# Decoder layer with block-gathered attention, cross attention and low-rank expert feed-forward

A Trainium2 kernel in Tile, and a series of changes to it. Each change is traced through the code, then its result is given.

The first phase walks 128 units, one per key-value group, token block of 512 and query head. In each unit PE forms scores against gathered and new keys, ACT takes exponentials, DVE (for part of the first three units, ACT) scales them, DVE transposes 32x32 blocks, and DMAs, by default on the SP queue, rearrange them for the value matmuls. Query, output and encoder projections are built from seven products of matrix quarters, whose sums of quarters are formed mostly on Pool in single-slot `big` tiles tagged `wq`, `wo`, `tx` and `so`. Later phases compute the encoder's keys and values, cross attention, layer norms and the feed-forward part. `tc.manual_schedule` keeps the listed engines in code order, while tracked tile accesses supply the semaphore waits and slot releases.

## The inputs

The reference program's inputs, by name, type and shape:

~~~text
x: float32 [32, 64, 512]
ctx_4096: float32 [32, 64, 512]
L0_attn_freqs_cos: float32 [1, 64]
L0_attn_freqs_sin: float32 [1, 64]
L0_attn_wq: float32 [4096, 512]
L0_attn_wk: float32 [1024, 512]
L0_attn_wv: float32 [1024, 512]
L0_attn_wo: float32 [512, 4096]
L0_attn_k_cache: float32 [128, 32, 8, 128]
L0_attn_v_cache: float32 [128, 32, 8, 128]
L0_attn_block_idx: int32 [16]
L0_xattn_Wq: float32 [512, 4096]
L0_xattn_bq: float32 [4096]
L0_xattn_Wkv: float32 [512, 2048]
L0_xattn_bkv: float32 [2048]
L0_xattn_Wo: float32 [4096, 512]
L0_xattn_bo: float32 [512]
L0_ffn_W: float32 [512, 512]
L0_ffn_b: float32 [512]
L0_ffn_A: float32 [8, 512, 16]
L0_ffn_B: float32 [8, 16, 512]
L0_ffn_p_scores: float32 [8]
~~~

## The kernel

This version passes the check below. Parts that the changes do not touch are left out, as marked.

~~~python
import math
from contextlib import ExitStack
import concourse.bass as bass
import concourse.tile as tile
from concourse import mybir
from concourse.masks import make_identity
from concourse._compat import with_exitstack
F32 = mybir.dt.float32
I32 = mybir.dt.int32
AF = mybir.ActivationFunctionType
ALU = mybir.AluOpType
AX = mybir.AxisListType
PSUM = bass.MemoryType.PSUM
P = 128
DIM = 512
NH, NKV, HD = 32, 8, 128
REP = NH // NKV
NT = 2048
SEQ = 64
TB = 512
NTB = NT // TB
TPB = TB // P
NC = DIM // P
BLOCK, NBLK, TOPK = 32, 128, 16
NSEL = BLOCK * TOPK
NKEY = NSEL + SEQ
NKC = (NKEY + P - 1) // P
HALF = NKEY // 2
SQ = 32
NQD = P // SQ
NBK = NKEY // SQ
MOVES = (
# ... lines 33 to 35 left out
SHARED, NPC = 4, 9
NE, RANK = 8, 16
LN_EPS = 1e-5
NORM_EPS = 1e-6
CLAMP = 0.5
SCALE = 1.0 / math.sqrt(HD)
# ... lines 42 to 72 left out
):
    nc = tc.nc
    const = ctx.enter_context(tc.tile_pool(name="const", bufs=1))
    act = ctx.enter_context(tc.tile_pool(name="act", bufs=1))
    small = ctx.enter_context(tc.tile_pool(name="small", bufs=4))
    big = ctx.enter_context(tc.tile_pool(name="big", bufs=1))
    dram = ctx.enter_context(tc.tile_pool(name="dram", bufs=1, space=bass.MemoryType.DRAM))
    ident = const.tile([P, P], F32, name="ident")
    make_identity(nc, ident)
    bk = const.tile([P, NKV], F32, name="bk")
    bv = const.tile([P, NKV], F32, name="bv")
    acc = [act.tile([P, TPB, DIM], F32, tag=f"acc{b}", name=f"acc{b}") for b in range(NTB)]
    xT = []
    def token_room(b, name):
        return act.tile([P, NC, TB], F32, tag=f"xT{b % 2}", name=name)
    def load_features(dst, src, tb, queue=nc.sync):
        queue.dma_start(
            out=dst, in_=src[:, tb * TB : (tb + 1) * TB].rearrange("(c p) n -> p c n", p=P)
        )
    def rows(src, tb):
        return src[tb * TB : (tb + 1) * TB, :].rearrange("(j p) f -> p j f", p=P)
    psum = []
    special = {}
    def bank(shape, name, tag=None):
        if tag in special:
            v = special[tag]
            return v.rearrange("p (a b) -> p a b", a=shape[1])
        return psum[-1].tile(shape, F32, tag=tag or "ps", name=name)
    def transpose_rows(src, dst, j, name, tag=None, eng=None):
        pt = bank([P, NC, P], name, tag)
        for c in range(NC):
            nc.tensor.transpose(pt[:, c, :], src[:, c * P : (c + 1) * P], ident)
        eng = eng or (nc.vector.tensor_copy if j % 2 else nc.scalar.copy)
        eng(dst[:, :, j * P : (j + 1) * P], pt)
    def transpose_block(tb, name):
        for j in range(TPB):
            transpose_rows(acc[tb][:, j, :], xT[tb], j, f"{name}_{tb}_{j}")
    def layernorm(tb, name):
        for part in layernorm_parts(tb, name):
            part()
    def layernorm_parts(tb, name, by_act=False):
        a = acc[tb]
        rstd = small.tile([P, TPB], F32, tag="rstd", name=f"rstd_{name}_{tb}")
        mv = small.tile([P, TPB, 2], F32, tag="mv", name=f"mv_{name}_{tb}")
        def stats():
            for j in range(TPB):
                st = small.tile([P, 6], F32, tag="st", name=f"st_{name}_{tb}_{j}")
                nc.vector.bn_stats(st, a[:, j, :])
                nc.vector.bn_aggr(mv[:, j, :], st)
            nc.vector.tensor_scalar_add(rstd, mv[:, :, 1], LN_EPS)
            nc.scalar.activation(rstd, rstd, AF.Sqrt)
        def scale():
            nc.vector.reciprocal(rstd, rstd)
            for j in range(TPB):
                nc.vector.tensor_scalar(
                    a[:, j, :], a[:, j, :], mv[:, j, 0:1], rstd[:, j : j + 1],
                    ALU.subtract, ALU.mult,
                )
        def scale_by_act():
            nc.vector.reciprocal(rstd, rstd)
            shift = small.tile([P, TPB], F32, tag="shift", name=f"shift_{name}_{tb}")
            nc.vector.scalar_tensor_tensor(shift, mv[:, :, 0], -1.0, rstd, ALU.mult, ALU.mult)
            for j in range(TPB):
                nc.scalar.activation(
                    a[:, j, :], a[:, j, :], AF.Identity, bias=shift[:, j : j + 1],
                    scale=rstd[:, j : j + 1],
                )
        return stats, scale_by_act if by_act else scale
    def layernorm_tile(tb, j, name):
        a = acc[tb][:, j, :]
        st = small.tile([P, 6], F32, tag="st", name=f"st_{name}_{tb}_{j}")
        nc.vector.bn_stats(st, a)
        mv = small.tile([P, 2], F32, tag="mv1", name=f"mv_{name}_{tb}_{j}")
        nc.vector.bn_aggr(mv, st)
        rstd = small.tile([P, 1], F32, tag="rstd1", name=f"rstd_{name}_{tb}_{j}")
# ... lines 148 to 151 left out
    HF = DIM // 2
    def quarter(i, j):
        return slice(2 * i, 2 * i + 2), slice(j * HF, (j + 1) * HF)
    def left_sums(eng, a11, a12, a21, a22, s):
        eng.tensor_tensor(s[3], a11, a21, ALU.subtract)
        eng.tensor_tensor(s[1], a21, a22, ALU.add)
        eng.tensor_tensor(s[2], s[1], a11, ALU.subtract)
        eng.tensor_tensor(s[4], a12, s[2], ALU.subtract)
    def right_sums(eng, b11, b12, b21, b22, t):
        eng.tensor_tensor(t[3], b22, b12, ALU.subtract)
        eng.tensor_tensor(t[1], b12, b11, ALU.subtract)
        eng.tensor_tensor(t[2], b22, t[1], ALU.subtract)
        eng.tensor_tensor(t[4], b21, t[2], ALU.subtract)
    def load_quarter(dst, src, i, j, queue=nc.sync):
        r = slice(i * HF, (i + 1) * HF)
        queue.dma_start(
            out=dst, in_=src[r, j * HF : (j + 1) * HF].rearrange("(c p) n -> p c n", p=P)
        )
    def operands(pre, name):
        return {i: big.tile([P, 2, HF], F32, tag=f"{pre}{i}", name=f"{name}_{i}")
                for i in range(1, 8)}
    def load_left(src, name, eng):
        w = operands("wq", name)
        s21 = w[5]
        for dst, (k, m) in ((w[1], (0, 0)), (w[2], (1, 0)), (w[4], (1, 1)), (s21, (0, 1))):
            load_quarter(dst, src, k, m)
        left_sums(eng, w[1], w[2], s21, w[4], {1: w[5], 2: w[6], 3: w[7], 4: w[3]})
        return w
    def load_right(src, name, eng, queue=nc.sync, first=None):
        w = first or load_right_first(src, name, queue)
        for i in range(3, 8):
            w[i] = big.tile([P, 2, HF], F32, tag=f"wo{i}", name=f"{name}_{i}")
        b12 = w[5]
        for dst, (k, n) in ((w[3], (1, 1)), (b12, (0, 1))):
            load_quarter(dst, src, k, n, queue)
        right_sums(eng, w[1], b12, w[2], w[3], {1: w[5], 2: w[6], 3: w[7], 4: w[4]})
        return w
    def load_right_first(src, name, queue=nc.sync):
        w = {i: big.tile([P, 2, HF], F32, tag=f"wo{i}", name=f"{name}_{i}") for i in (1, 2)}
        for i in (1, 2):
            load_quarter(w[i], src, i - 1, 0, queue)
        return w
    def token_sums(src, name, eng, pool=big, tag="tx"):
        b = {(i, j): src[:, quarter(i, j)[0], quarter(i, j)[1]]
             for i in range(2) for j in range(2)}
        t = {i: pool.tile([P, 2, HF], F32, tag=f"{tag}{i}", name=f"{name}_{i}")
             for i in range(1, 5)}
        right_sums(eng, b[0, 0], b[0, 1], b[1, 0], b[1, 1], t)
        return {1: b[0, 0], 2: b[1, 0], 3: b[1, 1], 4: t[4], 5: t[1], 6: t[2], 7: t[3]}
    def output_tiles(name):
        return [big.tile([P, 2, TB], F32, tag=f"oT{j}", name=f"{name}_{j}") for j in range(2)]
    def output_sums(o, name):
        a = {(i, j): o[j][:, :, i * HF : (i + 1) * HF] for i in range(2) for j in range(2)}
        t = {i: big.tile([P, 2, HF], F32, tag=f"so{i}", name=f"{name}_{i}") for i in range(1, 5)}
        sub = ALU.subtract
        nc.gpsimd.tensor_tensor(t[1], a[1, 0], a[1, 1], ALU.add)
        nc.gpsimd.tensor_tensor(t[2], t[1], a[0, 0], sub)
        nc.gpsimd.tensor_tensor(t[3], a[0, 0], a[1, 0], sub)
        nc.gpsimd.tensor_tensor(t[4], a[0, 1], t[2], sub)
        return {1: a[0, 0], 2: a[0, 1], 3: t[4], 4: a[1, 1], 5: t[1], 6: t[2], 7: t[3]}
    class Product:
        def __init__(self, left, right, name, tags):
            self.left, self.right, self.name, self.tags = left, right, name, tags
            self.banks = {}
            self.reads = []
        def read(self):
            while self.reads:
                self.reads.pop(0)()
        def mul(self, b, i, first=False):
            if first:
                self.banks[b] = bank([P, 2, HF], f"{self.name}{b}", self.tags[b])
# ... lines 223 to 230 left out
    class Queries(Product):
        def __init__(self, left, right, qT, name, tags, bias=None):
            super().__init__(left, right, name, tags)
            self.c = {(i, j): qT[:, quarter(i, j)[0], quarter(i, j)[1]]
                      for i in range(2) for j in range(2)}
            self.bias = bias
            self.early = False
        def final(self, y, i, j):
            c = self.c[i, j]
            if self.bias is None:
                nc.vector.tensor_tensor(c, y, c, ALU.add)
                return
            for m in range(2):
                nc.vector.scalar_tensor_tensor(
                    c[:, m, :], y[:, m, :], self.bias[2 * i + m], c[:, m, :], ALU.add, ALU.add
                )
# ... lines 247 to 279 left out
    class Projection(Product):
        def __init__(self, left, right, tb, name, tags):
            super().__init__(left, right, name, tags)
            self.acc = acc[tb]
            self.c = {(i, j): acc[tb][:, quarter(i, j)[0], quarter(i, j)[1]]
                      for i in range(2) for j in range(2)}
        def add(self, y, i, j):
            c = self.c[i, j]
            self.reads.append(lambda: nc.vector.tensor_tensor(c, y, c, ALU.add))
        def step(self, i):
# ... lines 290 to 305 left out
            elif i == 5:
                self.add(self.mul("z", 5, True), 1, 1)
            elif i == 3:
                self.add(self.mul("z", 3), 0, 1)
    class KeysValues(Product):
        def __init__(self, left, right, c, bias, name, tags):
            super().__init__(left, right, name, tags)
            self.c, self.bias = c, bias
        def mul(self, b, i, first=False):
            if first:
                self.banks[b] = bank([P, 2, HF], f"{self.name}{b}", self.tags[b])
            o, w, t = self.banks[b], self.left[i], self.right[i]
            for k in range(2):
                nc.tensor.matmul(
                    o[:, 0, :], w[:, k, :HD], t[:, k, :], start=(first and k == 0),
                    stop=False, skip_group_check=True,
                )
# ... lines 323 to 329 left out
        def copy(self, dst, src, i):
            nc.scalar.activation(dst[:, 0, :], src[:, 0, :], AF.Identity, bias=self.bias[i])
            nc.scalar.copy(dst[:, 1, :], src[:, 1, :])
        def add(self, dst, a, b):
            self.reads.append(lambda: nc.vector.tensor_tensor(dst, a, b, ALU.add))
        def step(self, i):
            c = self.c
            assert not self.reads
            if i == 1:
                x = self.mul("x", 1, True)
                self.copy(c[0, 1], x, 0)
                self.copy(c[1, 0], x, 1)
            elif i == 2:
                self.copy(c[0, 0], self.mul("x", 2), 0)
            elif i == 6:
                y = self.mul("y", 6, True)
                self.add(c[0, 1], y, c[0, 1])
            elif i == 5:
                self.z = self.mul("z", 5, True)
            elif i == 7:
                y = self.mul("y", 7)
                self.add(c[1, 1], y, c[1, 0])
                self.add(c[1, 1], self.z, c[1, 1])
            elif i == 4:
                y = self.mul("y", 4)
                self.add(c[1, 0], y, c[1, 0])
            elif i == 3:
                z = self.mul("z", 3)
                self.add(c[0, 1], z, c[0, 1])
    kv_all = [[dram.tile([P, 2, 2, HF], F32, name=f"kv{g}_{tb}") for tb in range(NTB)]
              for g in range(NKV)]
    KV_ORDER = (1, 6, 5, 7, 2, 4, 3)
# ... lines 362 to 375 left out
    def keys_values(gp, tb, tiles, tags):
        c = {(i, j): tiles[i][:, j, :, :] for i in range(2) for j in range(2)}
        bias = [bk[:, 2 * gp + i : 2 * gp + i + 1] for i in range(2)]
        return KeysValues(kvw[gp], encR[tb], c, bias, f"kv{gp}_{tb}", tags)
    def store_kv(gp, tb, tiles):
        for i in range(2):
            nc.sync.dma_start(out=kv_all[2 * gp + i][tb], in_=tiles[i])
    kvw, encT, encR = {}, {}, {}
    later = []
    with ExitStack() as ph:
        kv = ph.enter_context(tc.tile_pool(name="kv", bufs=2))
        kc = ph.enter_context(tc.tile_pool(name="kc", bufs=1))
        psum.append(ph.enter_context(tc.tile_pool(name="sps", bufs=1, space=PSUM)))
        sc = ph.enter_context(tc.tile_pool(name="sc", bufs=2, space=PSUM))
        sb = ph.enter_context(tc.tile_pool(name="sa", bufs=2))
        begin = ExitStack()
        begin.enter_context(tc.manual_schedule(engines={
            mybir.EngineType.PE, mybir.EngineType.DVE, mybir.EngineType.Pool,
            mybir.EngineType.Activation, mybir.EngineType.SP,
        }))
        NKT = NSEL // P
        blk = kc.tile([P, NKT], I32, name="blk")
        nc.sync.dma_start(out=blk, in_=block_idx)
        xTs = {0: token_room(0, "xT0")}
        wq0 = operands("wq", "wq0")
        q = {(i, j): xTs[0][:, quarter(i, j)[0], quarter(i, j)[1]]
             for i in range(2) for j in range(2)}
        cs = kc.tile([P, HD // 2], F32, name="cs")
        sn = kc.tile([P, HD // 2], F32, name="sn")
        cs2 = kc.tile([P, 1], F32, name="cs2")
        sn2 = kc.tile([P, 1], F32, name="sn2")
        for i, k in ((0, 1), (1, 2)):
            load_quarter(q[i, 0], xT_in, i, 0)
            load_quarter(wq0[k], wqT[:, : REP * HD], i, 0, nc.scalar)
        for dst, src in ((cs, cos.partition_broadcast(P)), (sn, sin.partition_broadcast(P)),
                         (cs2, cos2), (sn2, sin2)):
            nc.sync.dma_start(out=dst, in_=src)
        special["s0"] = sc.tile([P, 2, 512], F32, tag="sc", name="startbank")[:, 0, :]
        for _ in range(8):
            nc.tensor.matmul(special["s0"][:, :P], ident, ident, start=True, stop=True)
        off_i = kc.tile([P, 1], I32, name="off_i")
        for i in range(P // BLOCK):
# ... lines 418 to 421 left out
        off = kc.tile([P, 1], F32, name="off")
        nc.vector.tensor_copy(off, off_i)
        nc.vector.tensor_scalar(off, off, float(NKV), None, ALU.mult)
        blk_f = kc.tile([P, NKT], F32, name="blk_f")
        nc.vector.tensor_copy(blk_f, blk)
        row_f = kc.tile([P, NKT], F32, name="row_f")
        nc.vector.tensor_scalar(row_f, blk_f, float(BLOCK * NKV), off, ALU.mult, ALU.add)
        k_rows = k_cache.rearrange("n (h d) -> (n h) d", d=HD)
        v_rows = v_cache.rearrange("n (h d) -> (n h) d", d=HD)
        rows_cur, kn_cur, kr_cur, wkv_cur, kTs, vs = {}, {}, {}, {}, {}, {}
        def load_group(g, queue=nc.scalar):
            ws = []
            for tag, src in (("wk", wkT), ("wv", wvT)):
                w = kv.tile([P, NC, HD], F32, tag=tag, name=f"{tag}{g}", bufs=1)
                queue.dma_start(
                    out=w, in_=src[:, g * HD : (g + 1) * HD].rearrange("(c p) n -> p c n", p=P)
                )
                ws.append(w)
            wkv_cur[g] = ws
        def gather(g, dst, src, t):
            nc.gpsimd.indirect_dma_start(
                out=dst[:, t, :], out_offset=None, in_=src,
                in_offset=bass.IndirectOffsetOnAxis(ap=rows_cur[g][:, t : t + 1], axis=0),
            )
        def gather_keys(g, t):
            if t == 0:
                rows_cur[g] = kv.tile([P, NKT], I32, tag="row", name=f"row{g}")
                kn_cur[g] = kv.tile([P, NKT, HD], F32, tag="kn", name=f"kn{g}", bufs=1)
                kr_cur[g] = kv.tile([P, NKT, HD], F32, tag="kr", name=f"kr{g}", bufs=1)
                vs[g] = kv.tile([P, NKC, HD], F32, tag="v", name=f"v{g}")
            if g == 0:
                if t == 0:
                    nc.vector.tensor_scalar(rows_cur[g], row_f, 0.0, None, ALU.add)
            else:
                nc.vector.tensor_scalar(
                    rows_cur[g][:, t : t + 1], row_f[:, t : t + 1], float(g), None, ALU.add
                )
            gather(g, kn_cur[g], k_rows, t)
        def gather_values(g, t):
            gather(g, vs[g], v_rows, t)
        def rotate(g, t0=0, t1=NKT):
            kn = kn_cur[g][:, t0:t1, :].rearrange("p t (d two) -> p t d two", two=2)
            k4 = kr_cur[g][:, t0:t1, :].rearrange("p t (d two) -> p t d two", two=2)
            shape = [P, t1 - t0, HD // 2]
            c3 = cs[:, None, :].to_broadcast(shape)
            s3 = sn[:, None, :].to_broadcast(shape)
            tmp = kv.tile(shape, F32, tag="tmp", name=f"kt{g}_{t0}", bufs=1)
            tmq = kv.tile(shape, F32, tag="tmq", name=f"kq{g}_{t0}", bufs=1)
            e, o = kn[:, :, :, 0], kn[:, :, :, 1]
            nc.gpsimd.tensor_tensor(k4[:, :, :, 1], o, c3, ALU.mult)
            nc.vector.tensor_tensor(tmq, e, s3, ALU.mult)
            nc.vector.tensor_tensor(k4[:, :, :, 0], e, c3, ALU.mult)
            nc.vector.tensor_tensor(tmp, o, s3, ALU.mult)
            nc.gpsimd.tensor_tensor(k4[:, :, :, 1], k4[:, :, :, 1], tmq, ALU.subtract)
            nc.vector.tensor_tensor(k4[:, :, :, 0], k4[:, :, :, 0], tmp, ALU.add)
        x64 = kc.tile([P, NC, SEQ], F32, name="x64")
        def new_keys(g):
            wk, wv = wkv_cur.pop(g)
            src = xTs[0] if g == 0 else x64
            kTs[g] = kv.tile([P, NKEY], F32, tag="kT", name=f"kT{g}")
            new = bank([P, 1, TB], f"new{g}", "po1")[:, 0, :]
# ... lines 483 to 494 left out
            nc.scalar.activation(
                kTs[g].rearrange("p (s b k) -> p s b k", s=2, k=SQ)[:, :, SHARED, :],
                pk.rearrange("p (s k) -> p s k", s=2), AF.Copy, scale=nrm2,
            )
            nc.scalar.copy(vs[g][:, NKT, :], pv)
        def cached_keys(g, tag="po1"):
# ... lines 501 to 505 left out
            for r0, b0 in ((0, 0), (2, SHARED + 1)):
                nc.scalar.activation(
                    dst[:, :, b0 : b0 + NKT, :],
                    pt[:, :, r0 * SQ : (r0 + 2) * SQ].rearrange("p t (s k) -> p s t k", s=2),
                    AF.Copy, scale=SCALE,
                )
        units = [(g, tb, h) for g in range(NKV) for tb in range(NTB) for h in range(REP)]
        qTs, Ts, pTs, oTs, pos, ps_ = {}, {}, {}, {}, {}, {}
        def scores(n, i):
            g, tb, h = units[n]
            u = f"{g}_{tb}_{h}_{i}"
            s = sc.tile([P, 2, 512], F32, tag="sc", name=f"s{u}")
# ... lines 518 to 522 left out
            nmax = small.tile([P, 1], F32, tag="nmax", name=f"nmax{u}")
            nc.vector.tensor_reduce(nmax, s[:, :, :HALF], AX.XY, ALU.max, negate=True)
            p = sb.tile([P, NKEY], F32, tag="p", name=f"p{u}", bufs=4)
            den = small.tile([P, 1], F32, tag="den", name=f"den{u}")
            nc.scalar.activation(
                p.rearrange("q (a k) -> q a k", a=2), s[:, :, :HALF], AF.Exp,
                bias=nmax, accum_out=den,
            )
            if i == 0:
                Ts[n] = sb.tile([P, NBK, TPB, SQ], F32, tag="T", name=f"T{g}_{tb}_{h}")
                flush()
            else:
                turn(n, i - 1)
            nc.vector.reciprocal(den, den)
            if n == 0 or n < REP - 1 and i % 2:
                nc.scalar.activation(p, p, AF.Copy, scale=den)
            else:
                nc.vector.tensor_scalar(p, p, den, None, ALU.mult)
            ps_[n, i] = p
            if i == TPB - 1:
                turn(n, i)
        def turn(n, i):
            nc.vector.transpose(
                Ts[n][:, :, i, :], ps_.pop((n, i)).rearrange("q (b k) -> q b k", k=SQ)
            )
        def move(n, ranges=range(NQD), queue=nc.sync):
            if n // 2 not in pTs:
                pTs[n // 2] = sb.tile([P, NQD, NPC, P], F32, tag="pT", name=f"pT{n // 2}")
            for r in ranges:
                b0, nb, c0 = MOVES[n % 2][r]
                for a in range(NQD):
                    queue.dma_start(
                        out=pTs[n // 2][r * SQ : (r + 1) * SQ, a, c0 : c0 + nb, :],
                        in_=Ts[n][a * SQ : (a + 1) * SQ, b0 : b0 + nb, :, :].rearrange(
                            "p b t k -> p b (t k)"
                        ),
                    )
        def weighted(n, rows, v, chunk, **marks):
            nc.tensor.matmul(
                pos[n].rearrange("d (a q) -> d a q", a=NQD), vs[units[n][0]][rows, v, :],
                pTs[n // 2][rows, :, chunk, :], skip_group_check=True, **marks,
            )
        def values(n, c0, c1):
            g, tb, h = units[n]
            if c0 == 0:
                pos[n] = bank([P, TB], f"po{g}_{tb}_{h}", f"po{n % 2}")
            for c in range(c0, c1):
                chunk = c if n % 2 == 0 else SHARED + 1 + c
                weighted(n, slice(0, P), c, chunk, start=(c == 0), stop=False)
        def shared_values(n):
# ... lines 573 to 577 left out
            o = big.tile([P, 2, TB], F32, tag=f"oT{h // 2}", name=f"oT{g}_{tb}_{h // 2}")
# ... lines 579 to 585 left out
            if h == REP - 1:
                left = output_sums(oTs.pop(b), f"so{g}_{tb}")
                pjs[b] = Projection(left, wo_cur[g], tb, f"w{g}_{tb}", {k: "w" for k in "xyz"})
        wq_cur, wo_cur, tok, qrs, pjs, reads = {}, {}, {}, {}, {}, []
        wo_next = {}
        ORDER = (1, 2, 6, 7, 4, 5, 3)
        N = len(units)
        NB = N // REP
        PER = NTB * REP
        def columns(g):
            return slice(g * REP * HD, (g + 1) * REP * HD)
        def start_queries(b, tags):
            g, tb, _ = units[b * REP]
            qTs[b] = big.tile([P, REP, TB], F32, tag="qT", name=f"qT{g}_{tb}", bufs=2)
            qrs[b] = Queries(wq_cur[g], tok.pop(b), qTs[b], f"q{g}_{tb}", tags)
        def q_step(n):
            b = n // REP + 1
            if b < NB:
                if b not in qrs:
                    start_queries(b, {"x": "q", "y": "w" if b == 1 else "q", "z": "q"})
                    qrs[b].todo = list((1, 2, 6, 5, 7, 3, 4) if b == 1 else ORDER)
                    qrs[b].early = b == 1
                i = qrs[b].todo.pop(0)
                qrs[b].step(i)
                reads.append(qrs[b].read)
                if i in (5, 7) and not qrs[b].early and not {5, 7} & set(qrs[b].todo):
                    reads.append(qrs[b].corner)
        def w_step(b):
# ... lines 614 to 621 left out
            g, tb, _ = units[b * REP]
            if tb == NTB - 1 and g + 1 < NKV:
                src, name = woT[columns(g + 1), :], f"wo{g + 1}"
                if i == 2:
                    wo_next[g + 1] = load_right_first(src, name)
                if not pj.todo:
                    wo_cur[g + 1] = load_right(src, name, nc.gpsimd, first=wo_next.pop(g + 1))
            if not pj.todo:
                del pjs[b]
        def flush():
            while reads:
                reads.pop(0)()
        load_group(0)
        for i, k in ((0, 5), (1, 4)):
            load_quarter(q[i, 1], xT_in, i, 1)
            load_quarter(wq0[k], wqT[:, : REP * HD], i, 1, nc.scalar)
        nrm2 = kc.tile([P, 1], F32, name="nrm2")
        for dst, src in ((bk, xbk), (bv, xbv)):
            nc.sync.dma_start(out=dst, in_=src)
        xTs[1] = token_room(1, "xT1")
        load_features(xTs[1], xT_in, 1)
        wo_cur[0] = load_right_first(woT[columns(0), :], "wo0")
        sub = ALU.subtract
        t = {i: big.tile([P, 2, HF], F32, tag=f"tx{i}", name=f"tx0_{i}") for i in range(1, 5)}
        for j in range(NKT):
            gather_keys(0, j)
        nc.vector.tensor_tensor(nrm2, cs2, cs2, ALU.mult)
        nc.vector.tensor_tensor(sn2, sn2, sn2, ALU.mult)
        nc.vector.tensor_tensor(nrm2, nrm2, sn2, ALU.add)
        nc.vector.tensor_scalar(nrm2, nrm2, SCALE, None, ALU.mult)
        wq_cur[0] = wq0
        tok[0] = {1: q[0, 0], 2: q[1, 0], 3: q[1, 1], 4: t[4], 5: t[1], 6: t[2], 7: t[3]}
        start_queries(0, {"x": "q", "y": "w", "z": "po0"})
        first = qrs[0]
        c = first.c
        first.step(1)
        first.step(2)
        new_keys(0)
        rotate(0, 0, NKT // 2)
        rotate(0, NKT // 2, NKT)
        cached_keys(0, "s0")
        nc.gpsimd.tensor_tensor(wq0[7], wq0[1], wq0[5], sub)
        nc.gpsimd.tensor_tensor(wq0[5], wq0[5], wq0[4], ALU.add)
        nc.gpsimd.tensor_tensor(wq0[6], wq0[5], wq0[1], sub)
        nc.gpsimd.tensor_tensor(wq0[3], wq0[2], wq0[6], sub)
        nc.vector.tensor_tensor(t[1], q[0, 1], q[0, 0], sub)
        nc.vector.tensor_tensor(t[2], q[1, 1], t[1], sub)
        for j in range(NKT):
            gather_values(0, j)
        nc.gpsimd.tensor_copy(x64, xTs[0][:, :, :SEQ])
        def last_products(*made):
            for i in made:
                b, k, (ci, cj), old = {
                    5: ("z", 5, (1, 1), c[1, 0]), 6: ("y", 6, (0, 1), c[1, 0]),
                    3: ("z", 3, (0, 1), c[0, 1]), 7: ("y", 7, (1, 1), c[1, 1]),
                    4: ("y", 4, (1, 0), c[1, 0]),
                }[i]
                r = first.mul(b, k, i in (5, 6))
                nc.vector.tensor_tensor(c[ci, cj], r, old, ALU.add)
                if i == 5:
                    nc.vector.tensor_tensor(t[3], q[1, 1], q[0, 1], sub)
                elif i == 6:
                    nc.vector.tensor_tensor(t[4], q[1, 0], t[2], sub)
                elif i == 4:
                    tok[1] = token_sums(xTs[1], "tx1", nc.gpsimd)
        begin.close()
        filling = ExitStack()
        filling.enter_context(tc.manual_schedule(engines={
            mybir.EngineType.PE, mybir.EngineType.DVE, mybir.EngineType.Activation,
            mybir.EngineType.Pool,
        }))
        short = {0, 1, 2, *range(N - REP, N - 1)}
        gathers = {4: 0, 5: 1, 6: 2, 8: 3}
        for n in range(N):
            if n == 2:
                filling.close()
                ph.enter_context(tc.manual_schedule(engines={
                    mybir.EngineType.PE, mybir.EngineType.DVE, mybir.EngineType.Activation
                }))
            b, h = divmod(n, REP)
            g, r = units[n][0], n % PER
            if r == REP and g + 1 < NKV:
                load_group(g + 1)
            if r in gathers and g + 1 < NKV:
                gather_keys(g + 1, gathers[r])
            if 0 < n <= PER:
                b2, j = divmod(n - 1, TPB)
                nc.scalar.dma_start(out=acc[b2][:, j, :], in_=rows(x, b2)[:, j, :])
            if r == 2 * REP and g + 1 < NKV:
                later.append(lambda g=g: new_keys(g + 1))
            if r == 2 * REP + 1 and g + 1 < NKV:
                rotate(g + 1)
                later.append(lambda g=g: cached_keys(g + 1))
            if n == N - REP:
                encT[0] = big.tile([P, NC, TB], F32, tag="qT", name="encT0", bufs=2)
                load_features(encT[0], encT_in, 0)
            steps = {0: "qwqw", 1: "qw q", 2: "wqwq", 3: "w qw"}[h]
            def step(place):
                if n < REP:
                    if n == 0 and place < 3:
                        last_products(*((5,), (6, 3, 7), (4,))[place])
                    elif n == 0 or n == 1 or n == 2 and place in (0, 2):
                        q_step(n)
                elif steps[place] == "q":
                    q_step(n)
                elif steps[place] == "w":
                    w_step(b - 2 if h < 2 else b - 1)
                flush()
            def spare_bank():
                if n % 2 == 0 and later:
                    later.pop(0)()
            scores(n, 0)
# ... lines 734 to 738 left out
            if n >= 2:
                values(n - 2, 0, 2 if n % 2 == 0 else 3)
            step(1)
            scores(n, 2)
            step(2)
            if r in gathers and g + 1 < NKV:
                gather_values(g + 1, gathers[r])
            scores(n, 3)
            if n >= 2:
                values(n - 2, 2 if n % 2 == 0 else 3, NKT)
                if n % 2:
                    shared_values(n - 2)
            step(3)
            spare_bank()
            if h == REP - 1:
                if b + 2 < NB:
                    g2, tb2, _ = units[(b + 2) * REP]
                    if tb2 == 0:
                        wq_cur[g2] = load_left(wqT[:, columns(g2)], f"wq{g2}", nc.gpsimd)
                    tok[b + 2] = token_sums(xTs.pop(b + 2), f"tx{g2}_{tb2}", nc.gpsimd)
                elif b + 2 == NB:
                    kvw[0] = load_kv_left(0, "wq")
                else:
                    encR[0] = token_sums(encT[0], "te0", nc.gpsimd)
            if h == REP - 1 and b + 3 < NB or n == 0:
                b2 = b + 3 if n else 2
                xTs[b2] = token_room(b2, f"xT{b2}")
                load_features(xTs[b2], xT_in, b2 % NTB)
            if n == 1:
                wo_cur[0] = load_right(woT[columns(0), :], "wo0", nc.gpsimd, first=wo_cur[0])
            move(n, (0, 1, 2) if n in short else range(NQD))
        encT[1] = big.tile([P, NC, TB], F32, tag="qT", name="encT1", bufs=2)
        load_features(encT[1], encT_in, 1)
        room = sb.tile([P, NBK, TPB, SQ], F32, tag="T", name="kvroom")
        room = room.rearrange("p b t k -> p (b t k)")
        tiles = [
            room[:, i * 2 * TB : (i + 1) * 2 * TB].rearrange("p (j s n) -> p j s n", j=2, s=2)
            for i in range(2)
        ]
        kv0 = keys_values(0, 0, tiles, {"x": "q", "y": "y2", "z": "z2"})
        def kv_step(*steps):
            for i in steps:
                kv0.step(i)
                flush()
                kv0.read()
        spare = sc.tile([P, 2, 512], F32, tag="sc", name="kvbank")
        special["y2"], special["z2"] = spare[:, 0, :], spare[:, 1, :]
        flush()
        values(N - 2, 0, NKT)
# ... lines 788 to 803 left out
        store_kv(0, 0, tiles)
        encR[1] = token_sums(encT[1], "te1", nc.gpsimd, tag="so")
        for i in (6, 5, 7, 3, 4):
            pj.step(i)
            pj.read()
        psum.pop()
    with ExitStack() as ph:
        cb = ph.enter_context(tc.tile_pool(name="cb", bufs=1))
        kp = ph.enter_context(tc.tile_pool(name="kp", bufs=2))
        bq = cb.tile([P, NH], F32, name="bq")
        bo = cb.tile([P, DIM], F32, name="bo")
        nc.scalar.dma_start(out=bq, in_=xbq)
        nc.scalar.dma_start(out=bo, in_=xbo.partition_broadcast(P))
        bz = cb.tile([P, DIM], F32, name="bz")
        pe = cb.tile([P, 1], F32, name="pe")
        wq_cur, wo_cur, right = {}, {}, {}
        for tb in range(NTB):
            xT.append(token_room(tb, f"x1T{tb}") if tb < 2 else
                      cb.tile([P, NC, TB], F32, name=f"x1T{tb}"))
        def load_xq(g):
            src = xwq[:, g * REP * HD : (g + 1) * REP * HD]
            wq_cur[g] = load_left(src, f"xwq{g}", nc.gpsimd)
        def load_xo(g):
            wo_cur[g] = load_right(xwo[g * REP * HD : (g + 1) * REP * HD, :], f"xwo{g}", nc.gpsimd)
        with ExitStack() as st:
            ke = st.enter_context(tc.tile_pool(name="ke", bufs=1))
            psum.append(st.enter_context(tc.tile_pool(name="kps", bufs=1, space=PSUM)))
            st.enter_context(tc.manual_schedule(
                engines={mybir.EngineType.PE, mybir.EngineType.DVE}
            ))
            for tb in range(2, NTB):
                encT[tb] = ke.tile([P, NC, TB], F32, tag=f"encT{tb}", name=f"encT{tb}")
# ... lines 836 to 838 left out
            def rows_turn(src, dst, j, name):
                transpose_rows(src, dst, j, name, f"t{turns[0] % 2}")
                turns[0] += 1
            pairs = [(gp, tb) for gp in range(NKV // 2) for tb in range(NTB)][1:]
            for k, (gp, tb) in enumerate(pairs):
                if gp == 1:
                    stats, scale = layernorm_parts(tb, "a")
                    fill += [lambda: None, stats, lambda: None, scale]
                if gp == 2:
                    fill += [lambda tb=tb, j=j: rows_turn(
                        acc[tb][:, j, :], xT[tb], j, f"x1_{tb}_{j}") for j in range(TPB)]
                tiles = [ke.tile([P, 2, 2, HF], F32, tag=f"c{i}", name=f"c{gp}_{tb}_{i}", bufs=2)
                         for i in range(2)]
                pr = keys_values(gp, tb, tiles, {z: f"{z}{k % 2}" for z in "xyz"})
                for i in KV_ORDER:
                    pr.step(i)
                    pr.read()
                    if fill:
                        fill.pop(0)()
                if gp == 0 and tb < NTB - 1:
                    encR[tb + 1] = token_sums(
                        encT[tb + 1], f"te{tb + 1}", nc.gpsimd, ke, f"te{tb + 1}_"
                    )
                store_kv(gp, tb, tiles)
                if tb == NTB - 1 and gp < 2:
                    kvw[gp + 2] = load_kv_left(gp + 2, ("wq", "wo")[gp])
                if tb == NTB - 1 and gp == 2:
                    load_xq(0)
                if gp == 3 and tb == 0:
                    right[0] = token_sums(xT[0], "txx0", nc.gpsimd)
            load_xo(0)
            psum.pop()
        sb = ph.enter_context(tc.tile_pool(name="xa", bufs=2))
        cb2 = ph.enter_context(tc.tile_pool(name="cb2", bufs=1))
        psum.append(ph.enter_context(tc.tile_pool(name="xps", bufs=4, space=PSUM)))
        sc = ph.enter_context(tc.tile_pool(name="xsc", bufs=2, space=PSUM))
        pp = ph.enter_context(tc.tile_pool(name="xpo", bufs=1, space=PSUM))
        NPR = TPB // 2
        units = [(g, tb) for g in range(NKV) for tb in range(NTB)]
        kvs, qTs, ss, Ts, pTs, oTs, pjs = {}, {}, {}, {}, {}, {}, {}
        def load_kv(n):
            g, tb = units[n]
            kvs[n] = kp.tile([P, 2, 2, HF], F32, tag="kv", name=f"kvx{g}_{tb}")
            nc.sync.dma_start(out=kvs[n], in_=kv_all[g][tb])
        XYZ = {k: "ps" for k in "xyz"}
        def queries(n):
            g, tb = units[n]
            u = f"x{g}_{tb}"
            qTs[n] = big.tile([P, REP, TB], F32, tag="qT", name=f"qT{u}", bufs=2)
            bias = [bq[:, hh : hh + 1] for hh in range(g * REP, (g + 1) * REP)]
            q = Queries(wq_cur[g], right.pop(n), qTs[n], f"q{u}", XYZ, bias)
            return q
        def scores(n):
            for pr in range(2):
                g, tb = units[n]
                s = sc.tile([P, 2 * REP, SEQ], F32, tag="sc", name=f"sx{g}_{tb}_{pr}")
# ... lines 895 to 904 left out
        def largest(n, pr):
            mxs[pr] = small.tile([P, 2 * REP], F32, tag="mx", name=f"mx{n}_{pr}")
            nc.vector.tensor_reduce(mxs[pr], ss[n, pr], AX.X, ALU.max)
        def exponentials(n, pr):
            g, tb = units[n]
            s = ss.pop((n, pr))
            shape = [P, 2 * REP, SEQ]
            es[pr] = e = sb.tile(shape, F32, tag="e", name=f"ex{g}_{tb}_{pr}")
            nc.vector.tensor_tensor(e, s, mxs[pr][:, :, None].to_broadcast(shape), ALU.subtract)
            nc.scalar.activation(e, e, AF.Exp, scale=SCALE)
        def denominators(n, pr):
            dens[pr] = den = small.tile([P, 2 * REP], F32, tag="xden", name=f"denx{n}_{pr}")
            nc.vector.tensor_reduce(den, es[pr], AX.X, ALU.add)
        def weights(n, pr):
            e, den = es[pr], dens[pr]
            nc.vector.reciprocal(den, den)
            nc.vector.tensor_tensor(
                e, e, den[:, :, None].to_broadcast([P, 2 * REP, SEQ]), ALU.mult
            )
        def turn(n, pr):
            g, tb = units[n]
            if pr == 0:
                Ts[n] = sb.tile([P, 2, TPB * REP, SQ], F32, tag="T", name=f"Tx{g}_{tb}", bufs=1)
            nc.vector.transpose(
                Ts[n][:, :, pr * 2 * REP : (pr + 1) * 2 * REP, :].rearrange("p k r j -> p r k j"),
                es[pr].rearrange("p r (k i) -> p r k i", i=SQ),
            )
        def move(n):
            g, tb = units[n]
            T = Ts.pop(n)
            pT = sb.tile([P, 2, TPB * REP * SQ], F32, tag="pT", name=f"pTx{g}_{tb}", bufs=1)
            for b in range(2):
                for k in range(2):
                    for a in range(2):
                        o, i = b * SEQ + k * SQ, b * SEQ + a * SQ
                        nc.sync.dma_start(
                            out=pT[o : o + SQ, a, :],
                            in_=T[i : i + SQ, k, :, :].rearrange("p r j -> p (r j)"),
                        )
            pTs[n] = pT
        def attend(n):
# ... lines 946 to 949 left out
            for pr in range(2):
                for b in range(2):
                    name = f"pox{g}_{tb}_{pr}_{b}"
                    po[pr, b] = (bank([P, 2, REP * SEQ], name) if pr else
                                 pp.tile([P, 2, REP * SEQ], F32, tag=f"po{b}", name=name))
# ... lines 955 to 967 left out
            for pr in range(2):
                for j in range(2):
                    for b in range(2):
# ... lines 971 to 974 left out
                        if b == 0:
                            nc.scalar.activation(dst, src, AF.Identity, bias=bias)
                        else:
                            nc.vector.tensor_scalar(dst, src, bias, None, ALU.add)
            left = output_sums(oTs.pop(n), f"sox{g}_{tb}")
            pjs[n] = Projection(left, wo_cur[g], tb, f"wx{g}_{tb}", XYZ)
            del pTs[n], kvs[n]
        def project(n, *steps):
# ... lines 983 to 986 left out
            if steps[-1] == 4:
                del pjs[n]
                if g == NKV - 1:
                    stats, scale = layernorm_parts(tb, "x", by_act=True)
                    stats()
                    scales.append(scale)
                    later.append(lambda: transpose_block(tb, "x2"))
        def load_ffn():
            wf = cb2.tile([P, NC, DIM], F32, name="wf")
            nc.sync.dma_start(out=wf, in_=wT.rearrange("(c p) n -> p c n", p=P))
            af = cb2.tile([P, NC, NE * RANK], F32, name="af")
            nc.sync.dma_start(out=af, in_=fa.rearrange("(c p) n -> p c n", p=P))
            bm = cb2.tile([P, DIM], F32, name="bm")
# ... lines 1000 to 1007 left out
        def feed_forward(tb):
# ... lines 1009 to 1014 left out
            uT = sb.tile([P, TB], F32, tag="uT", name=f"uT{tb}")
            nc.vector.tensor_scalar(uT, pu, pe, None, ALU.mult)
            for i in range(TPB):
# ... lines 1018 to 1028 left out
                nrm = small.tile([P, 2], F32, tag="nrm", name=f"nrm{u}")
                sqm = sb.tile([P, DIM], F32, tag="en", name=f"sqm{u}", bufs=3)
                nc.scalar.activation(sqm, pm, AF.Square, accum_out=nrm[:, 1:2])
                z = sb.tile([P, DIM], F32, tag="en", name=f"z{u}", bufs=3)
                nc.vector.tensor_tensor(z, pz, bz, ALU.add)
                sqz = sb.tile([P, DIM], F32, tag="en", name=f"sqz{u}", bufs=3)
# ... lines 1035 to 1037 left out
                gam = small.tile([P, 1], F32, tag="gam", name=f"gam{u}")
# ... lines 1039 to 1046 left out
        def next_tokens(n, part):
# ... lines 1048 to 1052 left out
            for i in (4,) if part else (1, 2, 3):
                next_t[i] = big.tile([P, 2, HF], F32, tag=f"tx{i}", name=f"txx{n}_{i}")
# ... lines 1055 to 1063 left out
        N = len(units)
# ... lines 1065 to 1069 left out
        def parts(n, *made):
            for part, pr in made:
                if n < N:
                    part(n, pr)
        def steps(n, *made):
            if n >= 0:
                project(n, *made)
# ... lines 1077 to 1149 left out
def kernel(**inputs):
# ... lines 1151 to 1184 left out
    for name, a in laid.items():
        a = np.ascontiguousarray(a)
        arrays[f"in_{name}"] = a
        args.append(
            nc.dram_tensor(f"in_{name}", a.shape, mybir.dt.from_np(a.dtype), kind="ExternalInput").ap()
        )
    args.append(nc.dram_tensor("out_0", (NT, DIM), F32, kind="ExternalOutput").ap())
# ... lines 1192 to 1196 left out
~~~

## The check

Each version is built for the chip and then run in the instruction-level simulator with its race detector on. The run must end, and the outputs must be finite and agree with the reference within bounds. A version can fail by a data race (a PSUM bank conflict among them), a semaphore race, a deadlock, NaN or inf, wrong values, a read of memory that it has not written, or a refusal by the build. The simulator fills memory that was never written with NaN and refuses most reads of bytes that still belong to an earlier tile. Tile gives a tile its slot at its first write; tiles of one tag take their slots in the order in which the code first writes them, while other ready work may be reordered; a deadlock over slots is found when the kernel is built.

## Change 1, to the kernel above

~~~diff
--- before.py
+++ after.py
@@ -534,10 +534,7 @@
             else:
                 turn(n, i - 1)
             nc.vector.reciprocal(den, den)
-            if n == 0 or n < REP - 1 and i % 2:
-                nc.scalar.activation(p, p, AF.Copy, scale=den)
-            else:
-                nc.vector.tensor_scalar(p, p, den, None, ALU.mult)
+            nc.vector.tensor_scalar(p, p, den, None, ALU.mult)
             ps_[n, i] = p
             if i == TPB - 1:
                 turn(n, i)
~~~

The change removes the branch that scaled `p` with `nc.scalar.activation` for some early units, so that every unit scales `p` with `nc.vector.tensor_scalar`. Two things are to be checked: whether `nc.vector.tensor_scalar` reads `den` only after `nc.vector.reciprocal` has written it, and whether every `turn` reads `p` only after the in-place scaling has finished.

`scores` has ACT write `p` and `den` together, through `AF.Exp` with `accum_out=den`. On DVE, `nc.vector.reciprocal(den, den)` and `nc.vector.tensor_scalar(p, p, den, None, ALU.mult)` follow. The Trainium skill's VectorE page says that program order alone does not protect a `[P, 1]` result which the next DVE instruction takes as its scalar. Both instructions access the tile `den`, so the read-after-write is tracked and gets its semaphore wait.

The removed branch covered eight scalings: four at n = 0, and i = 1 and 3 at n = 1 and n = 2. `ps_[n, i] = p` still follows the scaling. `turn(n, i - 1)` runs in the next call, and i = 3 is turned at the end of its own, so every transpose stands behind the multiply in DVE's manual order and waits for it through `p`.

The multiply waits for `AF.Exp`, which waits for `nmax`, issued earlier on DVE, so no circle arises. `AF.Copy` with `scale=den` forms the same product.

Verdict: it passes the check.

Result: the version passed the check.

## Change 2, to the kernel above

~~~diff
--- before.py
+++ after.py
@@ -666,9 +666,11 @@
         nc.gpsimd.tensor_tensor(wq0[3], wq0[2], wq0[6], sub)
         nc.vector.tensor_tensor(t[1], q[0, 1], q[0, 0], sub)
         nc.vector.tensor_tensor(t[2], q[1, 1], t[1], sub)
+        tok[1] = token_sums(xTs[1], "tx1", nc.gpsimd)
         for j in range(NKT):
             gather_values(0, j)
         nc.gpsimd.tensor_copy(x64, xTs[0][:, :, :SEQ])
+        wo_cur[0] = load_right(woT[columns(0), :], "wo0", nc.gpsimd, first=wo_cur[0])
         def last_products(*made):
             for i in made:
                 b, k, (ci, cj), old = {
@@ -685,19 +687,12 @@
                 elif i == 4:
                     tok[1] = token_sums(xTs[1], "tx1", nc.gpsimd)
         begin.close()
-        filling = ExitStack()
-        filling.enter_context(tc.manual_schedule(engines={
-            mybir.EngineType.PE, mybir.EngineType.DVE, mybir.EngineType.Activation,
-            mybir.EngineType.Pool,
+        ph.enter_context(tc.manual_schedule(engines={
+            mybir.EngineType.PE, mybir.EngineType.DVE, mybir.EngineType.Activation
         }))
         short = {0, 1, 2, *range(N - REP, N - 1)}
         gathers = {4: 0, 5: 1, 6: 2, 8: 3}
         for n in range(N):
-            if n == 2:
-                filling.close()
-                ph.enter_context(tc.manual_schedule(engines={
-                    mybir.EngineType.PE, mybir.EngineType.DVE, mybir.EngineType.Activation
-                }))
             b, h = divmod(n, REP)
             g, r = units[n][0], n % PER
             if r == REP and g + 1 < NKV:
@@ -764,8 +759,6 @@
                 b2 = b + 3 if n else 2
                 xTs[b2] = token_room(b2, f"xT{b2}")
                 load_features(xTs[b2], xT_in, b2 % NTB)
-            if n == 1:
-                wo_cur[0] = load_right(woT[columns(0), :], "wo0", nc.gpsimd, first=wo_cur[0])
             move(n, (0, 1, 2) if n in short else range(NQD))
         encT[1] = big.tile([P, NC, TB], F32, tag="qT", name="encT1", bufs=2)
         load_features(encT[1], encT_in, 1)
~~~

The change adds an early `token_sums` call for `tok[1]`, moves `load_right` for `wo_cur[0]` ahead of the loop, and ends Pool's manual schedule at `begin.close()`. Two things are to be checked: whether the `tx1` to `tx4` slots can be released in the order in which the `tx0` and both sets of `tx1` tiles are first written, and whether `load_right` has its inputs at its new place.

The `tx0` tiles `t[1]` and `t[2]` are first written on DVE just above the new call, `t[3]` and `t[4]` only in `last_products`. The new `token_sums` runs on Pool, and `right_sums` writes its tiles in the order 3, 1, 2, 4. Pool `big` has bufs=1, so in tags `tx1` and `tx2` the `tx0` tile comes first, but in `tx3` and `tx4` the new call's tile does.

Pool's sum into tile 2 waits for the `tx2` slot, held by the `tx0` tile `t[2]`. That tile has the reader `nc.vector.tensor_tensor(t[4], q[1, 0], t[2], sub)`, the first write of the `tx0` tile in tag `tx4`. Its turn comes after the new call's tile 4, which is computed from the new call's tile 2. The circle is closed. The `token_sums` kept at `i == 4` queues behind it: the first set's tile 1 stays held for the stuck sum.

`load_right` has its inputs: `load_right_first` fills two quarters, its own SP loads the others. Its sums only stand behind the stuck Pool work, so the build deadlocks.

Verdict: it deadlocks.

Result: the version deadlocked.

~~~text
DeadlockException: Deadlock detected!
Tile xT2_395 (needed by I-396, InstDMACopy from kernel.py::89) is waiting for a slot of tag 'xT0' of pool 'act' (bufs=1); all of that tag's slots are held by xT0_131.
Tile xT3_640 (needed by I-641, InstDMACopy from kernel.py::89) is waiting for a slot of tag 'xT1' of pool 'act' (bufs=1); all of that tag's slots are held by xT1_184.
Tile wq1_1_1435 (needed by I-1442, InstDMACopy from kernel.py::167) is waiting for a slot of tag 'wq1' of pool 'big' (bufs=1); all of that tag's slots are held by wq0_1_132.
Tile wq1_2_1436 (needed by I-1443, InstDMACopy from kernel.py::167) is waiting for a slot of tag 'wq2' of pool 'big' (bufs=1); all of that tag's slots are held by wq0_2_133.
[cut]
~~~

## Change 3, to the kernel above

~~~diff
--- before.py
+++ after.py
@@ -666,9 +666,11 @@
         nc.gpsimd.tensor_tensor(wq0[3], wq0[2], wq0[6], sub)
         nc.vector.tensor_tensor(t[1], q[0, 1], q[0, 0], sub)
         nc.vector.tensor_tensor(t[2], q[1, 1], t[1], sub)
+        tok[1] = token_sums(xTs[1], "tx1", nc.gpsimd)
         for j in range(NKT):
             gather_values(0, j)
         nc.gpsimd.tensor_copy(x64, xTs[0][:, :, :SEQ])
+        wo_cur[0] = load_right(woT[columns(0), :], "wo0", nc.gpsimd, first=wo_cur[0])
         def last_products(*made):
             for i in made:
                 b, k, (ci, cj), old = {
@@ -682,22 +684,13 @@
                     nc.vector.tensor_tensor(t[3], q[1, 1], q[0, 1], sub)
                 elif i == 6:
                     nc.vector.tensor_tensor(t[4], q[1, 0], t[2], sub)
-                elif i == 4:
-                    tok[1] = token_sums(xTs[1], "tx1", nc.gpsimd)
         begin.close()
-        filling = ExitStack()
-        filling.enter_context(tc.manual_schedule(engines={
-            mybir.EngineType.PE, mybir.EngineType.DVE, mybir.EngineType.Activation,
-            mybir.EngineType.Pool,
+        ph.enter_context(tc.manual_schedule(engines={
+            mybir.EngineType.PE, mybir.EngineType.DVE, mybir.EngineType.Activation
         }))
         short = {0, 1, 2, *range(N - REP, N - 1)}
         gathers = {4: 0, 5: 1, 6: 2, 8: 3}
         for n in range(N):
-            if n == 2:
-                filling.close()
-                ph.enter_context(tc.manual_schedule(engines={
-                    mybir.EngineType.PE, mybir.EngineType.DVE, mybir.EngineType.Activation
-                }))
             b, h = divmod(n, REP)
             g, r = units[n][0], n % PER
             if r == REP and g + 1 < NKV:
@@ -764,8 +757,6 @@
                 b2 = b + 3 if n else 2
                 xTs[b2] = token_room(b2, f"xT{b2}")
                 load_features(xTs[b2], xT_in, b2 % NTB)
-            if n == 1:
-                wo_cur[0] = load_right(woT[columns(0), :], "wo0", nc.gpsimd, first=wo_cur[0])
             move(n, (0, 1, 2) if n in short else range(NQD))
         encT[1] = big.tile([P, NC, TB], F32, tag="qT", name="encT1", bufs=2)
         load_features(encT[1], encT_in, 1)
~~~

The change moves `token_sums` for `tok[1]` and `load_right` for `wo_cur[0]` ahead of the loop, and ends Pool's manual schedule at `begin.close()`. Two things are to be checked: whether `gather_values(0, j)`, now behind `token_sums` on Pool, can fill `vs[0]` before `values` reads it, and whether `t[3]` and `t[4]` can get their slots with `token_sums` writing those tags first.

Pool stays in manual order until `begin.close()`, so the four `gather_values(0, j)` follow `token_sums`. Its sums into tiles 1 and 2 wait for the `tx1` and `tx2` slots of the `tx0` tiles, which unit 0's `last_products` reads. `values` first reads `vs[0]` at n = 2, behind those products on PE. This place makes no circle by itself; it depends on the next one.

Each `tx` tag has one slot. `right_sums` writes its tile 3 first, needing only `xTs[1]`, and stands before `last_products` in the code, so it takes the `tx3` slot. `tok[1]` keeps that tile as entry 7 for block 1's queries, issued by `q_step` from place 3 of unit 0 onward.

DVE reaches `nc.vector.tensor_tensor(t[3], q[1, 1], q[0, 1], sub)` at product 5 and waits for that slot. Product 7 of block 0, at place 1, needs this `t[3]`, and block 1's products stand behind it on PE. The slot therefore never comes free. `t[4]`, behind `t[3]` on DVE, never reads `t[2]`, so Pool's sum into tile 2 is stuck as well: a deadlock.

Verdict: it deadlocks.

Result: the version deadlocked.

~~~text
DeadlockException: Deadlock detected!
Tile xT2_387 (needed by I-388, InstDMACopy from kernel.py::89) is waiting for a slot of tag 'xT0' of pool 'act' (bufs=1); all of that tag's slots are held by xT0_131.
Tile xT3_632 (needed by I-633, InstDMACopy from kernel.py::89) is waiting for a slot of tag 'xT1' of pool 'act' (bufs=1); all of that tag's slots are held by xT1_184.
Tile wq1_1_1427 (needed by I-1434, InstDMACopy from kernel.py::167) is waiting for a slot of tag 'wq1' of pool 'big' (bufs=1); all of that tag's slots are held by wq0_1_132.
Tile wq1_2_1428 (needed by I-1435, InstDMACopy from kernel.py::167) is waiting for a slot of tag 'wq2' of pool 'big' (bufs=1); all of that tag's slots are held by wq0_2_133.
[cut]
~~~

## Change 4, to the kernel above

~~~diff
--- before.py
+++ after.py
@@ -645,6 +645,12 @@
         t = {i: big.tile([P, 2, HF], F32, tag=f"tx{i}", name=f"tx0_{i}") for i in range(1, 5)}
         for j in range(NKT):
             gather_keys(0, j)
+        nc.vector.tensor_tensor(t[1], q[0, 1], q[0, 0], sub)
+        nc.vector.tensor_tensor(wq0[7], wq0[1], wq0[5], sub)
+        nc.vector.tensor_tensor(wq0[5], wq0[5], wq0[4], ALU.add)
+        nc.vector.tensor_tensor(t[2], q[1, 1], t[1], sub)
+        nc.vector.tensor_tensor(wq0[6], wq0[5], wq0[1], sub)
+        nc.vector.tensor_tensor(wq0[3], wq0[2], wq0[6], sub)
         nc.vector.tensor_tensor(nrm2, cs2, cs2, ALU.mult)
         nc.vector.tensor_tensor(sn2, sn2, sn2, ALU.mult)
         nc.vector.tensor_tensor(nrm2, nrm2, sn2, ALU.add)
@@ -669,6 +675,7 @@
         for j in range(NKT):
             gather_values(0, j)
         nc.gpsimd.tensor_copy(x64, xTs[0][:, :, :SEQ])
+        wo_cur[0] = load_right(woT[columns(0), :], "wo0", nc.gpsimd, first=wo_cur[0])
         def last_products(*made):
             for i in made:
                 b, k, (ci, cj), old = {
@@ -685,19 +692,12 @@
                 elif i == 4:
                     tok[1] = token_sums(xTs[1], "tx1", nc.gpsimd)
         begin.close()
-        filling = ExitStack()
-        filling.enter_context(tc.manual_schedule(engines={
-            mybir.EngineType.PE, mybir.EngineType.DVE, mybir.EngineType.Activation,
-            mybir.EngineType.Pool,
+        ph.enter_context(tc.manual_schedule(engines={
+            mybir.EngineType.PE, mybir.EngineType.DVE, mybir.EngineType.Activation
         }))
         short = {0, 1, 2, *range(N - REP, N - 1)}
         gathers = {4: 0, 5: 1, 6: 2, 8: 3}
         for n in range(N):
-            if n == 2:
-                filling.close()
-                ph.enter_context(tc.manual_schedule(engines={
-                    mybir.EngineType.PE, mybir.EngineType.DVE, mybir.EngineType.Activation
-                }))
             b, h = divmod(n, REP)
             g, r = units[n][0], n % PER
             if r == REP and g + 1 < NKV:
@@ -764,8 +764,6 @@
                 b2 = b + 3 if n else 2
                 xTs[b2] = token_room(b2, f"xT{b2}")
                 load_features(xTs[b2], xT_in, b2 % NTB)
-            if n == 1:
-                wo_cur[0] = load_right(woT[columns(0), :], "wo0", nc.gpsimd, first=wo_cur[0])
             move(n, (0, 1, 2) if n in short else range(NQD))
         encT[1] = big.tile([P, NC, TB], F32, tag="qT", name="encT1", bufs=2)
         load_features(encT[1], encT_in, 1)
~~~

The change adds the `wq0`, `t[1]` and `t[2]` sums on the vector engine after `gather_keys`, moves `load_right` for `wo_cur[0]` ahead of the loop, and ends Pool's manual schedule at `begin.close()`. Two things are to be checked: whether `wq0[3]`, `wq0[5]`, `wq0[6]` and `wq0[7]` hold the intended sums when `last_products` reads them, and whether `load_right` has its inputs at its new place.

`wq0[1]`, `wq0[2]`, `wq0[5]` and `wq0[4]` are loaded with the quarters (0, 0), (1, 0), (0, 1) and (1, 1); call them A, B, C and D. The new DVE lines leave `wq0[7]` = A - C, `wq0[5]` = C + D, `wq0[6]` = C + D - A and `wq0[3]` = B - C - D + A. The four `nc.gpsimd.tensor_tensor` lines remain below, and tracked dependencies make them run on these results.

The in-place line `nc.gpsimd.tensor_tensor(wq0[5], wq0[5], wq0[4], ALU.add)` now gives C + 2D. `wq0[7]` becomes A - C - D, `wq0[6]` becomes C + 2D - A, and `wq0[3]` loses a further D. Repeating `t[1]` and `t[2]` is harmless, since `q` is unchanged. `last_products` reads the doubled sums, which act as if C were C + D, so D also multiplies the first 256 features for heads 2 and 3. `wq_cur[0] = wq0` carries this to all four blocks of group 0.

`load_right` has its inputs: two quarters from `load_right_first`, two from its own loads, with `t[3]` formed before `w[5]` is overwritten. The kernel ends with wrong attention outputs.

Verdict: it gives wrong values.

Result: the version gave wrong values.

~~~text
output 0 (32, 64, 512): relative error 2.761e-01 (under 2e-2 is asked for); farthest at (8, 6, 181): -0.34489676356315613 for 1.9418503046035767
~~~

## Change 5, on top of change 1

~~~diff
--- before.py
+++ after.py
@@ -638,6 +638,7 @@
         xTs[1] = token_room(1, "xT1")
         load_features(xTs[1], xT_in, 1)
         wo_cur[0] = load_right_first(woT[columns(0), :], "wo0")
+        special["s0"] = sc.tile([P, 2, 512], F32, tag="sc", name="startbank")[:, 0, :]
         sub = ALU.subtract
         t = {i: big.tile([P, 2, HF], F32, tag=f"tx{i}", name=f"tx0_{i}") for i in range(1, 5)}
         for j in range(NKT):
@@ -663,9 +664,11 @@
         nc.gpsimd.tensor_tensor(wq0[3], wq0[2], wq0[6], sub)
         nc.vector.tensor_tensor(t[1], q[0, 1], q[0, 0], sub)
         nc.vector.tensor_tensor(t[2], q[1, 1], t[1], sub)
+        tok[1] = token_sums(xTs[1], "tx1", nc.gpsimd)
         for j in range(NKT):
             gather_values(0, j)
         nc.gpsimd.tensor_copy(x64, xTs[0][:, :, :SEQ])
+        wo_cur[0] = load_right(woT[columns(0), :], "wo0", nc.gpsimd, first=wo_cur[0])
         def last_products(*made):
             for i in made:
                 b, k, (ci, cj), old = {
@@ -679,22 +682,13 @@
                     nc.vector.tensor_tensor(t[3], q[1, 1], q[0, 1], sub)
                 elif i == 6:
                     nc.vector.tensor_tensor(t[4], q[1, 0], t[2], sub)
-                elif i == 4:
-                    tok[1] = token_sums(xTs[1], "tx1", nc.gpsimd)
         begin.close()
-        filling = ExitStack()
-        filling.enter_context(tc.manual_schedule(engines={
-            mybir.EngineType.PE, mybir.EngineType.DVE, mybir.EngineType.Activation,
-            mybir.EngineType.Pool,
+        ph.enter_context(tc.manual_schedule(engines={
+            mybir.EngineType.PE, mybir.EngineType.DVE, mybir.EngineType.Activation
         }))
         short = {0, 1, 2, *range(N - REP, N - 1)}
         gathers = {4: 0, 5: 1, 6: 2, 8: 3}
         for n in range(N):
-            if n == 2:
-                filling.close()
-                ph.enter_context(tc.manual_schedule(engines={
-                    mybir.EngineType.PE, mybir.EngineType.DVE, mybir.EngineType.Activation
-                }))
             b, h = divmod(n, REP)
             g, r = units[n][0], n % PER
             if r == REP and g + 1 < NKV:
@@ -761,8 +755,6 @@
                 b2 = b + 3 if n else 2
                 xTs[b2] = token_room(b2, f"xT{b2}")
                 load_features(xTs[b2], xT_in, b2 % NTB)
-            if n == 1:
-                wo_cur[0] = load_right(woT[columns(0), :], "wo0", nc.gpsimd, first=wo_cur[0])
             move(n, (0, 1, 2) if n in short else range(NQD))
         encT[1] = big.tile([P, NC, TB], F32, tag="qT", name="encT1", bufs=2)
         load_features(encT[1], encT_in, 1)
~~~

The change takes a second `startbank` for `special["s0"]`, moves `token_sums` for `tok[1]` and `load_right` ahead of the loop, and ends Pool's manual schedule at `begin.close()`. Two things are to be checked: whether the `tx` slots can pass between the `tx0` and `tx1` tiles in first-write order without a cycle of waits, and whether both `startbank` tiles release their `sc` slots before `scores` needs them.

Every `tx` tag has one slot in `big`. In code order DVE writes the `tx0` tiles `t[1]` and `t[2]`, then Pool's `right_sums` writes `tx1` tiles 3, 1, 2 and 4, and `last_products` writes the `tx0` tiles `t[3]` and `t[4]` after that. Tile 3 of `tx1` thus owns `tx3`, and `tok[1]` holds it as entry 7 until block 1's products, which `q_step` starts at place 3 of unit 0.

At product 5 DVE waits for `tx3` to write `t[3]`. `first.mul` for product 7, at place 1, needs that `t[3]`, and PE's manual order puts block 1's products behind it, so the owner is never released. A further wait hangs on it: Pool's tile 2 waits for `t[2]`, whose reader, the write of `t[4]`, follows `t[3]` on DVE.

The two `startbank` tiles are in order. The first is accessed by the eight warm-up matmuls only; the second serves `cached_keys(0, "s0")` and is read out by its `AF.Copy` activations. Both precede `scores` and fit the two `sc` slots. The build still ends in a deadlock over the `tx` slots.

Verdict: it deadlocks.

Result: the version deadlocked.

~~~text
DeadlockException: Deadlock detected!
Tile xT2_388 (needed by I-389, InstDMACopy from kernel.py::89) is waiting for a slot of tag 'xT0' of pool 'act' (bufs=1); all of that tag's slots are held by xT0_131.
Tile xT3_633 (needed by I-634, InstDMACopy from kernel.py::89) is waiting for a slot of tag 'xT1' of pool 'act' (bufs=1); all of that tag's slots are held by xT1_184.
Tile wq1_1_1428 (needed by I-1435, InstDMACopy from kernel.py::167) is waiting for a slot of tag 'wq1' of pool 'big' (bufs=1); all of that tag's slots are held by wq0_1_132.
Tile wq1_2_1429 (needed by I-1436, InstDMACopy from kernel.py::167) is waiting for a slot of tag 'wq2' of pool 'big' (bufs=1); all of that tag's slots are held by wq0_2_133.
[cut]
~~~
